# A change to a kernel

A Trainium2 kernel in raw Bass. Each change is traced through the code before it is run; then its result is given, and at the end why.

## The kernel

This version passes the check below. Parts that the changes do not touch are left out, as marked.

~~~python
import concourse.bass as bass
from concourse import mybir
from contextlib import ExitStack
F32 = mybir.dt.float32
F16 = mybir.dt.float16
I32 = mybir.dt.int32
U32 = mybir.dt.uint32
ALU = mybir.AluOpType
ACT = mybir.ActivationFunctionType
AX = mybir.AxisListType.X
P = 128
TAPS = 9
OFFS = 27
OPAD = 32
RB = 4
TILE = 128
MACRO = 4
MPX = TILE * MACRO
CORNERS = 4
PAIR = 2
SLOTS = 3
GN_EPS = 1e-5
BN_EPS = 1e-5
WRANGE = 64.0
GROUP = 8
class Shapes:
    def __init__(self, x):
        self.B, self.C, self.H, self.W = x.shape
        self.KC = self.C // P
        self.HW = self.H * self.W
        self.NB = self.H // RB
        self.BPX = RB * self.W
        self.BT = self.BPX // TILE
        self.NT = self.B * self.HW // TILE
        self.NM = self.NT // MACRO
        self.TH, self.TW = self.H + 1, self.W + 1
# ... lines 37 to 43 stand in the diff
    def __call__(self, instruction):
        self.at += 1
        instruction.then_inc(self.sem, 1)
        self.eng.wait_ge(self.sem, self.at)
class Tools:
    def __init__(self, nc, sh, keep):
        self.nc, self.sh, self.keep = nc, sh, keep
    def sem(self, name):
        return self.keep.enter_context(self.nc.semaphore(name))
    def sb(self, name, shape, dt, stack=None):
        return (stack or self.keep).enter_context(self.nc.sbuf_tensor(name, shape, dt))
    def ps(self, name, shape, dt, stack):
        return stack.enter_context(self.nc.psum_tensor(name, shape, dt))
def open_count(t, K, eng, sem):
    i, K.opened = K.opened, K.opened + 1
    eng.dma_start(K.opening[0:1, i * P:(i + 1) * P], K.dram["ident"][0:1, :]).then_inc(sem, 16)
def newton_rsqrt(dve, link, v, root, out, tmp):
    link(dve.reciprocal(out, root))
    link(dve.tensor_tensor(tmp, out, out, ALU.mult))
    link(dve.tensor_tensor(tmp, tmp, v, ALU.mult))
    link(dve.tensor_scalar(tmp, tmp, -0.5, 1.5, ALU.mult, ALU.add))
    link(dve.tensor_tensor(out, out, tmp, ALU.mult))
def phase_constants(t, K, dram):
    nc, sh = t.nc, t.sh
    loaded, zero_ready, zeroed = t.sem("const_loaded"), t.sem("zero_ready"), t.sem("border_zeroed")
    rows = sh.TH
    with ExitStack() as st:
        zeros = t.sb("zeros", [P, 2 * sh.C], F32, st)
        block = st.enter_context(nc.Block())
        @block.vector
        def _(dve):
            dve.memset(zeros[:, :], 0.0).then_inc(zero_ready, 1)
        @block.sync
        def _(sp):
            n = 0
            for dst, src in ((K.ident, dram["ident"]), (K.gmat, dram["gmat"]), (K.fold, dram["fold"])):
                sp.dma_start(dst[:, :], src).then_inc(loaded, 16)
                n += 16
            sp.wait_ge(zero_ready, 1)
            z = 0
            for b in range(sh.B):
                tab = dram["table"][b * sh.TH * sh.TW:(b + 1) * sh.TH * sh.TW, :].rearrange(
                    "(y x) (s c) -> y x s c", x=sh.TW, c=sh.C)
                for slot, (dy, dx) in enumerate(((0, 0), (1, 0), (0, 1), (1, 1))):
                    sp.dma_start(tab[dy * sh.H, :, slot, :], zeros[0:sh.TW, 0:sh.C]).then_inc(zeroed, 16)
                    sp.dma_start(tab[1 - dy:1 - dy + sh.H, dx * sh.W, slot, :],
                                 zeros[0:sh.H, 0:sh.C]).then_inc(zeroed, 16)
                    z += 32
            sp.wait_ge(loaded, n)
            sp.wait_ge(zeroed, z)
    assert rows <= P
def phase_input_stats(t, K, x):
    nc, sh = t.nc, t.sh
# ... lines 97 to 99 left out
    with ExitStack() as st:
        xin = [t.sb(f"stat_in{i}", [P, sh.CH], F32, st) for i in range(2)]
        block = st.enter_context(nc.Block())
        @block.sync
        def _(sp):
            with sp.Fori(0, sh.B * sh.KC) as bk:
                for c in range(sh.NCH):
                    sp.wait_ge(used, bk * sh.NCH + (c + 1))
                    sp.dma_start(xin[c % 2][:, :], src[bk, :, c * sh.CH:(c + 1) * sh.CH])\
                        .then_inc(loaded[c % 2], 16)
        @block.vector
        def _(dve):
            dve.sem_inc(used, 2)
            with dve.Fori(0, sh.B * sh.KC) as bk:
                for c in range(sh.NCH):
                    dve.wait_ge(loaded[c % 2], bk * (8 * sh.NCH) + 16 * (c // 2 + 1))
                    for j in range(sh.CH // 512):
                        i = dve.bn_stats(K.xstats[:, bk, c * (sh.CH // 512) + j, :],
                                         xin[c % 2][:, j * 512:(j + 1) * 512])
                    i.then_inc(used, 1)
def phase_group_norm(t, K, tag):
    nc, sh = t.nc, t.sh
    n = sh.B * sh.KC
    dve_step = t.sem(f"gn_step{tag}")
# ... lines 124 to 126 left out
    with ExitStack() as st:
# ... lines 128 to 136 left out
        block = st.enter_context(nc.Block())
        @block.vector
        def _(dve):
            link = Link(dve, dve_step)
            for i in range(n):
                link(dve.bn_aggr(mv[:, i, :], K.xstats[:, i, :, :].rearrange("p a b -> p (a b)")))
            dve.tensor_copy(mean[:, :], mv[:, :, 0]).then_inc(mean_ready, 1)
            dve.wait_ge(mean_summed, 1)
            link(dve.tensor_copy(gmean[:, :], ps_mean[:, 0:n]))
            link(dve.tensor_tensor(dev[:, :], mean[:, :], gmean[:, :], ALU.subtract))
            link(dve.tensor_tensor(dev[:, :], dev[:, :], dev[:, :], ALU.mult))
            dve.tensor_tensor(dev[:, :], dev[:, :], mv[:, :, 1], ALU.add).then_inc(var_ready, 1)
            dve.wait_ge(var_summed, 1)
            dve.tensor_scalar(var[:, :], ps_var[:, 0:n], GN_EPS, None, ALU.add).then_inc(root_asked, 1)
            dve.wait_ge(root_done, 1)
            newton_rsqrt(dve, link, var[:, :], root[:, :], K.gscale[:, :], tmp[:, :])
            link(dve.tensor_tensor(tmp[:, :], gmean[:, :], K.gscale[:, :], ALU.mult))
            dve.tensor_scalar(K.gshift[:, :], tmp[:, :], -1.0, None, ALU.mult)
        @block.tensor
        def _(pe):
            pe.wait_ge(mean_ready, 1)
            pe.matmul(ps_mean[:, 0:n], K.gmat[:, :], mean[:, :], start=True, stop=True).then_inc(mean_summed, 1)
            pe.wait_ge(var_ready, 1)
            pe.matmul(ps_var[:, 0:n], K.gmat[:, :], dev[:, :], start=True, stop=True).then_inc(var_summed, 1)
        @block.scalar
        def _(act):
            act.wait_ge(root_asked, 1)
            act.activation(root[:, :], var[:, :], ACT.Sqrt).then_inc(root_done, 1)
def phase_weights(t, K, w, tag):
    nc, sh = t.nc, t.sh
    nd, no = sh.KC * TAPS * sh.C, sh.KC * TAPS * OFFS
    wd_loaded, wo_loaded, small_loaded = (t.sem(f"{n}_loaded{tag}") for n in ("wd", "wo", "small"))
    dve_step = t.sem(f"w_step{tag}")
    max_ready, max_done = t.sem(f"w_max_ready{tag}"), t.sem(f"w_max_done{tag}")
    with ExitStack() as st:
# ... lines 172 to 176 left out
        block = st.enter_context(nc.Block())
        wo3 = wo[:, :].rearrange("p (a o) -> p a o", o=OFFS)
        @block.sync
        def _(sp):
            sp.dma_start(wd[:, :].rearrange("p (k n) -> p k n", k=sh.KC),
                         w["w_dcn"].rearrange("(k p) t o -> p k (t o)", p=P)).then_inc(wd_loaded, 16)
            sp.dma_start(wo[:, :].rearrange("p (k n) -> p k n", k=sh.KC),
                         w["w_off"].rearrange("(k p) t o -> p k (t o)", p=P)).then_inc(wo_loaded, 16)
            for j in range(sh.BT):
                sp.dma_start(K.boff[:, j, :], w["b_off"].rearrange("(a n) -> a n", a=1)
                             .to_broadcast([P, OFFS])).then_inc(small_loaded, 16)
            for i, name in enumerate(K.vec_names):
                sp.dma_start(K.vecs[:, i, :], w[name]).then_inc(small_loaded, 16)
            sp.wait_ge(small_loaded, 16 * (sh.BT + len(K.vec_names)))
        @block.vector
        def _(dve):
            link = Link(dve, dve_step)
# ... lines 194 to 199 left out
            dve.wait_ge(max_done, 1)
            link(dve.tensor_scalar(K.unscale[:, :], gmax[:, :], 1e-30, 1.0 / WRANGE, ALU.max, ALU.mult))
            link(dve.reciprocal(inv[:, :], K.unscale[:, :]))
            link(dve.tensor_scalar(K.woh[:, :, 0:OFFS], wo3, inv[:, 1:2], None, ALU.mult))
            dve.scalar_tensor_tensor(K.wol[:, :, 0:OFFS], wo3, inv[:, 1:2], K.woh[:, :, 0:OFFS],
                                     ALU.mult, ALU.subtract)
            link(dve.tensor_scalar(K.wdh[:, :], wd[:, :], inv[:, 0:1], None, ALU.mult))
            dve.scalar_tensor_tensor(K.wdl[:, :], wd[:, :], inv[:, 0:1], K.wdh[:, :], ALU.mult, ALU.subtract)
        @block.gpsimd
        def _(pool):
            pool.wait_ge(max_ready, 2)
            pool.partition_all_reduce(gmax[:, :], amax[:, :], P, bass.bass_isa.ReduceOp.max).then_inc(max_done, 1)
def phase_prepare(t, K, x, table, tag):
# ... lines 213 to 222 stand in the diff
    conv_done = t.sem(f"off_conv{tag}")
# ... lines 224 to 229 stand in the diff
    with ExitStack() as st:
        raw = [t.sb(f"raw{i}{tag}", [P, KC, HR, W], F32, st) for i in range(2)]
        xn = [t.sb(f"xn{i}{tag}", [P, KC, HR, W], F32, st) for i in range(2)]
        xh = [t.sb(f"xh{i}{tag}", [P, KC, HR, W + 2], F16, st) for i in range(2)]
# ... lines 234 to 258 stand in the diff
            act.sem_inc(om_copied, 2)
            def copy_offsets(n, par):
# ... lines 261 to 269 stand in the diff
                    i = act.activation(xn[par][:, k, lo:hi, :], raw[par][:, k, lo:hi, :], ACT.Identity,
                                       bias=K.gshift[:, bass.ds(b * KC + k, 1)],
                                       scale=K.gscale[:, bass.ds(b * KC + k, 1)])
# ... lines 273 to 278 stand in the diff
                if not top:
# ... lines 280 to 311 stand in the diff
                                          xh[par][:, k, lo:hi, 1:W + 1], ALU.subtract)
                i.then_inc(low_done, 1)
                dve.wait_ge(turned, n + 3)
                dve.wait_ge(written[par], n * 32 + (16 - 32 * par))
# ... lines 316 to 324 stand in the diff
        def _(pe):
            pe.sem_inc(turned, 2)
            pe.sem_inc(conv_done, 2)
            pe.sem_inc(om_turned, 2)
            pe.wait_ge(pads, 1)
            def turn_offsets(n, par):
                pe.wait_ge(om_copied, n + 3)
                pe.wait_ge(om_done, n + 1)
                for j in range(sh.BT):
# ... lines 334 to 350 stand in the diff
                        g = q % 4
                        ky, kx = tap // 3, tap % 3
                        i = pe.matmul(ps_om[par][g * OPAD:(g + 1) * OPAD, 0:sh.BPX],
                                      wt[:, k * TAPS + tap, :],
                                      xt[par][:, k, ky:ky + RB, kx:kx + W],
                                      start=(pas == 0 and q < 4), stop=(pas == 2 and q >= len(terms) - 4))
                i.then_inc(conv_done, 1)
                if bottom:
                    turn_offsets(n, par)
            blocks(pe, turn_and_convolve)
        @block.sync
# ... lines 362 to 368 stand in the diff
                                 .rearrange("r x c -> x r c"), stage[par][:, :, :]).then_inc(written[par], 16)
# ... lines 370 to 421 stand in the diff
    SPI = 2 * TAPS
    gathered = [[t.sem(f"gathered{i}_{j}{tag}") for j in range(MACRO // PAIR)] for i in range(SLOTS)]
    idx_ready = t.sem(f"idx_ready{tag}")
    corner0 = t.sem(f"corner0{tag}")
    mixed = t.sem(f"mixed{tag}")
    sampled = t.sem(f"sampled{tag}")
    turned = t.sem(f"s_turned{tag}")
    high_done = t.sem(f"s_high{tag}")
    low_done = t.sem(f"s_low{tag}")
    convolved = t.sem(f"convolved{tag}")
    evacuated = t.sem(f"evacuated{tag}")
    finished = t.sem(f"finished{tag}")
    stored = [t.sem(f"stored{i}{tag}") for i in range(2)]
    res_loaded = [t.sem(f"res_loaded{i}{tag}") for i in range(2)] if residual is not None else None
    MPI = sh.HW // MPX
    def by_pixel(a):
        return a.rearrange("b (k p) h w -> b p k (h w)", p=P)
    with ExitStack() as st:
        G = [t.sb(f"G{i}{tag}", [P, MACRO, CORNERS * C], F32, st) for i in range(SLOTS)]
        acc = [t.sb(f"acc{i}{tag}", [P, MACRO, C], F32, st) for i in range(2)]
        sh_ = [t.sb(f"samp_h{i}{tag}", [P, KC, MPX], F16, st) for i in range(2)]
        sl_ = [t.sb(f"samp_l{i}{tag}", [P, KC, MPX], F16, st) for i in range(2)]
        outs = [t.sb(f"outs{i}{tag}", [P, KC, MPX], F32, st) for i in range(2)]
        idxs = [t.sb(f"idxs{i}{tag}", [P, MACRO, TAPS], U32, st) for i in range(2)]
        res = [t.sb(f"res{i}{tag}", [P, KC, MPX], F32, st) for i in range(2)] if residual is not None else None
        ps_t = [t.ps(f"ps_t{i}{tag}", [P, KC, MPX], F32, st) for i in range(2)]
        ps_o = [t.ps(f"ps_o{i}{tag}", [P, KC, MPX], F32, st) for i in range(2)]
        block = st.enter_context(nc.Block())
        @block.gpsimd
        def _(pool):
            with pool.Fori(0, sh.NM // 2) as it:
                for s in range(SPI):
                    n, mp, tap, slot = it * SPI + s, s // TAPS, s % TAPS, s % SLOTS
                    if tap == 0:
                        pool.wait_ge(idx_ready, it * 2 + (mp + 1))
                    for j in range(MACRO):
                        if j % PAIR == 0:
                            pool.wait_ge(sampled, n * MACRO + (j + PAIR))
                            pool.nop(nofuse=True)
                        pool.indirect_dma_start(
                            G[slot][:, j, :], None, table,
                            bass.IndirectOffsetOnAxis(idxs[mp][:, j, tap:tap + 1], 0))\
                            .then_inc(gathered[slot][j // PAIR], 16)
        def weight(it, s, j, corner):
            tile = it * (2 * MACRO) + (s // TAPS * MACRO + j)
            return K.wts[:, bass.ds(tile, 1), s % TAPS, corner]
        @block.scalar
        def _(act):
            act.sem_inc(evacuated, 2)
            def high(it, s):
                n, par = it * SPI + s, s % 2
                act.wait_ge(turned, n + 3)
                act.wait_ge(convolved, n + 1)
                act.activation(sh_[par][:, :, :], ps_t[par][:, :, :], ACT.Copy).then_inc(high_done, 1)
            def evacuate(it, mp):
                m = it * 2 + mp
                act.wait_ge(convolved, it * SPI + (mp + 1) * TAPS + 2)
# ... lines 479 to 488 left out
            with act.Fori(0, sh.NM // 2) as it:
                for s in range(SPI):
                    n, slot, par = it * SPI + s, s % SLOTS, s % 2
                    act.wait_ge(turned, n + 1)
# ... lines 493 to 506 left out
        def _(dve):
            dve.sem_inc(sampled, SLOTS * MACRO)
            dve.sem_inc(low_done, 2)
            dve.sem_inc(finished, 2)
            def stage_rows(tile, mp):
                dve.tensor_copy(idxs[mp][:, :, :], K.idx[:, tile, :]).then_inc(idx_ready, 1)
            def low(it, s):
                n, par = it * SPI + s, s % 2
                dve.wait_ge(high_done, n + 1)
                dve.tensor_tensor(sl_[par][:, :, :], ps_t[par][:, :, :], sh_[par][:, :, :], ALU.subtract)\
                    .then_inc(low_done, 1)
# ... lines 518 to 528 left out
            with dve.Fori(0, sh.NM // 2) as it:
                for s in range(SPI):
                    n, slot, par = it * SPI + s, s % SLOTS, s % 2
                    if s % TAPS == 0:
                        dve.wait_ge(sampled, (n + SLOTS) * MACRO)
                        stage_rows(bass.ds(it * (2 * MACRO) + (s // TAPS + 1) * MACRO, MACRO),
                                   (s // TAPS + 1) % 2)
                    for pair in range(MACRO // PAIR):
                        for corner in range(1, CORNERS):
                            for half in range(PAIR):
                                j = pair * PAIR + half
                                if corner == 1:
                                    dve.wait_ge(corner0, n * MACRO + j + 1)
                                else:
                                    dve.wait_ge(mixed, (n * (MACRO // PAIR) + pair) * (2 * PAIR)
                                                + ((corner - 2) * PAIR + half + 1))
                                dve.scalar_tensor_tensor(
                                    acc[par][:, j, :], G[slot][:, j, corner * C:(corner + 1) * C],
                                    weight(it, s, j, corner), acc[par][:, j, :], ALU.mult, ALU.add)\
                                    .then_inc(sampled if corner == CORNERS - 1 else mixed, 1)
# ... lines 549 to 555 left out
        def _(pe):
            pe.sem_inc(turned, 2)
            pe.sem_inc(convolved, 2)
            def turn(it, s):
                n, par = it * SPI + s, s % 2
                pe.wait_ge(sampled, (n + 1 + SLOTS) * MACRO)
                pe.wait_ge(low_done, n + 1)
# ... lines 563 to 566 left out
                i.then_inc(turned, 1)
            def convolve(it, s):
                n, par, mp, tap = it * SPI + s, s % 2, s // TAPS, s % TAPS
                pe.wait_ge(low_done, n + 3)
                if tap == 0:
                    pe.wait_ge(evacuated, it * 2 + (mp + 1))
                for o in range(KC):
                    for k in range(KC):
                        at = (k * TAPS + tap) * C + o * P
# ... lines 576 to 587 left out
        def _(sp):
            for mp in range(2):
                open_count(t, K, sp, stored[mp])
            with sp.Fori(0, sh.B) as b:
                with sp.Fori(0, MPI // 2) as q:
                    for mp in range(2) if residual is not None else ():
                        sp.wait_ge(finished, b * MPI + q * 2 + (mp + 1))
# ... lines 595 to 597 left out
                    for mp in range(2):
                        sp.wait_ge(evacuated if residual is None else finished, b * MPI + q * 2 + (mp + 3))
                        sp.dma_start(by_pixel(dst)[b, :, :, bass.ds(q * (2 * MPX) + mp * MPX, MPX)],
                                     outs[mp][:, :, :]).then_inc(stored[mp], 16)
            for mp in range(2):
                sp.wait_ge(stored[mp], 16 * (sh.NM // 2) + 16)
def phase_out_scale(t, K, running, tag):
    nc, sh = t.nc, t.sh
    v = {name: K.vecs[:, i, :] for i, name in enumerate(K.vec_names)}
    un = K.unscale[:, 0:1]
    dve_step = t.sem(f"os_step{tag}")
    root_asked, root_done = t.sem(f"os_root_asked{tag}"), t.sem(f"os_root_done{tag}")
    with ExitStack() as st:
# ... lines 611 to 614 left out
        block = st.enter_context(nc.Block())
        @block.vector
        def _(dve):
            link = Link(dve, dve_step)
            if not running:
                link(dve.memset(tmp[:, :], 1.0))
                dve.tensor_scalar(K.oscale[:, :], tmp[:, :], un, None, ALU.mult)
                dve.tensor_copy(K.oshift[:, :], v["b_dcn"])
                return
            dve.tensor_scalar(var[:, :], v["bn_var"], BN_EPS, None, ALU.add).then_inc(root_asked, 1)
            dve.wait_ge(root_done, 1)
            newton_rsqrt(dve, link, var[:, :], root[:, :], inv[:, :], tmp[:, :])
            link(dve.tensor_tensor(inv[:, :], inv[:, :], v["gamma"], ALU.mult))
            dve.tensor_scalar(K.oscale[:, :], inv[:, :], un, None, ALU.mult)
            link(dve.tensor_tensor(tmp[:, :], v["b_dcn"], v["bn_mean"], ALU.subtract))
            link(dve.tensor_tensor(tmp[:, :], tmp[:, :], inv[:, :], ALU.mult))
            dve.tensor_tensor(K.oshift[:, :], tmp[:, :], v["beta"], ALU.add)
        @block.scalar
        def _(act):
            if running:
                act.wait_ge(root_asked, 1)
                act.activation(root[:, :], var[:, :], ACT.Sqrt).then_inc(root_done, 1)
def phase_batch_norm(t, K, tag):
    nc, sh = t.nc, t.sh
    v = {name: K.vecs[:, i, :] for i, name in enumerate(K.vec_names)}
    dve_step = t.sem(f"bn_step{tag}")
    root_asked, root_done = t.sem(f"bn_root_asked{tag}"), t.sem(f"bn_root_done{tag}")
    with ExitStack() as st:
# ... lines 643 to 646 left out
        block = st.enter_context(nc.Block())
        @block.vector
        def _(dve):
            link = Link(dve, dve_step)
            for k in range(sh.KC):
                link(dve.bn_aggr(mv[:, k, :], K.ystats[:, k, :, :].rearrange("p a b -> p (a b)")))
            dve.tensor_scalar(var[:, :], mv[:, :, 1], BN_EPS, None, ALU.add).then_inc(root_asked, 1)
            dve.wait_ge(root_done, 1)
            newton_rsqrt(dve, link, var[:, :], root[:, :], K.bscale[:, :], tmp[:, :])
            link(dve.tensor_tensor(K.bscale[:, :], K.bscale[:, :], v["gamma"], ALU.mult))
            link(dve.tensor_tensor(tmp[:, :], mv[:, :, 0], K.bscale[:, :], ALU.mult))
            dve.tensor_tensor(K.bshift[:, :], v["beta"], tmp[:, :], ALU.subtract)
        @block.scalar
        def _(act):
            act.wait_ge(root_asked, 1)
            act.activation(root[:, :], var[:, :], ACT.Sqrt).then_inc(root_done, 1)
def phase_residual(t, K, x, y, dst, tag):
    nc, sh = t.nc, t.sh
    loaded = [t.sem(f"r_loaded{i}{tag}") for i in range(2)]
    relued = t.sem(f"r_relued{tag}")
    done = t.sem(f"r_done{tag}")
    stored = [t.sem(f"r_stored{i}{tag}") for i in range(2)]
    view = {n: a.rearrange("b (k p) h w -> b k p (h w)", p=P) for n, a in (("x", x), ("y", y), ("d", dst))}
    per = sh.KC * sh.NCH
    with ExitStack() as st:
# ... lines 672 to 674 left out
        block = st.enter_context(nc.Block())
        @block.sync
        def _(sp):
            with sp.Fori(0, sh.B) as b:
                for k in range(sh.KC):
                    for c in range(sh.NCH):
                        i, px = c % 2, slice(c * sh.CH, (c + 1) * sh.CH)
                        sp.wait_ge(done, b * per + (k * sh.NCH + c + 1))
                        sp.dma_start(yb[i][:, :], view["y"][b, k, :, px]).then_inc(loaded[i], 16)
                        sp.dma_start(xb[i][:, :], view["x"][b, k, :, px]).then_inc(loaded[i], 16)
        @block.scalar
        def _(act):
            with act.Fori(0, sh.B) as b:
                for k in range(sh.KC):
                    for c in range(sh.NCH):
                        i = c % 2
                        act.wait_ge(loaded[i], b * (per * 16) + (k * sh.NCH + c - i) * 16 + 32)
                        act.activation(yb[i][:, :], yb[i][:, :], ACT.Relu, bias=K.bshift[:, k:k + 1],
                                       scale=K.bscale[:, k:k + 1]).then_inc(relued, 1)
        @block.vector
        def _(dve):
            dve.sem_inc(done, 2)
            with dve.Fori(0, sh.B) as b:
                for k in range(sh.KC):
                    for c in range(sh.NCH):
                        i, n = c % 2, b * per + k * sh.NCH + c
                        dve.wait_ge(relued, n + 1)
                        dve.wait_ge(stored[i], b * (per * 8) + ((k * sh.NCH + c - i) * 8 + 16))
                        dve.tensor_tensor(ob[i][:, :], yb[i][:, :], xb[i][:, :], ALU.add).then_inc(done, 1)
                        dve.wait_ge(done, n + 3)
                        for j in range(sh.CH // 512):
                            q = dve.bn_stats(K.xstats[:, bass.ds(b * sh.KC + k, 1), c * (sh.CH // 512) + j, :],
                                             ob[i][:, j * 512:(j + 1) * 512])
                        q.then_inc(K.counted, 1)
        @block.gpsimd
        def _(pool):
            for i in range(2):
                open_count(t, K, pool, stored[i])
            with pool.Fori(0, sh.B) as b:
                for k in range(sh.KC):
                    for c in range(sh.NCH):
                        i, n, px = c % 2, b * per + k * sh.NCH + c, slice(c * sh.CH, (c + 1) * sh.CH)
                        pool.wait_ge(K.counted, n + 1)
                        pool.dma_start(view["d"][b, k, :, px], ob[i][:, :]).then_inc(stored[i], 16)
            for i in range(2):
                pool.wait_ge(stored[i], 8 * sh.B * per + 16)
class Kept:
    pass
def deformable_net(nc, x, layers, consts, out):
    sh = Shapes(x)
    KC, C = sh.KC, sh.C
    with ExitStack() as keep:
        t = Tools(nc, sh, keep)
        K = Kept()
        K.ident = t.sb("ident", [P, P], F32)
        K.gmat = t.sb("gmat", [P, P], F32)
        K.fold = t.sb("fold", [P, OPAD], F32)
        K.xstats = t.sb("xstats", [P, sh.B * KC, sh.HW // 512, 6], F32)
        K.ystats = t.sb("ystats", [P, KC, sh.NM, 6], F32)
        K.gscale = t.sb("gscale", [P, sh.B * KC], F32)
        K.gshift = t.sb("gshift", [P, sh.B * KC], F32)
        K.oscale = t.sb("oscale", [P, KC], F32)
        K.oshift = t.sb("oshift", [P, KC], F32)
        K.bscale = t.sb("bscale", [P, KC], F32)
        K.bshift = t.sb("bshift", [P, KC], F32)
        K.unscale = t.sb("unscale", [P, 2], F32)
        K.vecs = t.sb("vecs", [P, 5, KC], F32)
        K.boff = t.sb("boff", [P, sh.BT, OFFS], F32)
        K.wdh = t.sb("wdh", [P, KC * TAPS * C], F16)
# ... lines 744 to 750 stand in the diff
        K.counted = t.sem("counted")
        table = nc.dram_tensor("table", [sh.B * sh.TH * sh.TW, CORNERS * C], F32).ap()
        y = nc.dram_tensor("conv_out", [sh.B, C, sh.H, sh.W], F32).ap()
        x1 = nc.dram_tensor("layer_out", [sh.B, C, sh.H, sh.W], F32).ap()
        dram = dict(consts, table=table)
        K.dram = dram
        phase_constants(t, K, dram)
        phase_input_stats(t, K, x)
        for layer, w in enumerate(layers):
            tag = f"_{layer}"
            src = x if layer == 0 else x1
            running = "bn_var" in w
            K.vec_names = [n for n in ("b_dcn", "gamma", "beta", "bn_mean", "bn_var") if n in w]
            phase_group_norm(t, K, tag)
# ... lines 765 to 771 stand in the diff
                phase_sample(t, K, table, y, None, tag)
                phase_batch_norm(t, K, tag)
                phase_residual(t, K, src, y, x1, tag)
def kernel(**inputs):
    import numpy as np
    import concourse.bacc as bacc
    from concourse.bass_utils import run_bass_kernel_spmd
    x = np.ascontiguousarray(inputs["x"])
    B, C, H, W = x.shape
    arrays = {"x": x}
    for layer in range(2):
        pre = f"L{layer}_conv_"
        for name in ("w_off", "b_off", "w_dcn", "b_dcn", "gamma", "beta") + (("bn_mean", "bn_var") if layer else ()):
            a = np.asarray(inputs[pre + name])
            if name.startswith("w_"):
                a = a.reshape(a.shape[0], C, TAPS).transpose(1, 2, 0)
            elif name != "b_off":
                a = a.reshape(C // P, P).T
            arrays[f"l{layer}_{name}"] = np.ascontiguousarray(a)
# ... lines 791 to 798 stand in the diff
    arrays["fold"] = (chan[:, None] % OPAD == np.arange(OPAD)[None, :]).astype(np.float32)
    nc = bacc.Bacc("TRN2", target_bir_lowering=False, num_devices=1)
    aps = {name: nc.dram_tensor(f"in_{name}", a.shape, mybir.dt.from_np(a.dtype), kind="ExternalInput").ap()
# ... lines 802 to 808 stand in the diff
~~~

## The check

Each version is built for the chip and then run in the instruction-level simulator with its race detector on. The run must end, and the outputs must be finite and agree with the reference within bounds. A version can fail by a data race, a semaphore race, a deadlock, NaN or inf, wrong values, a read of memory that it has not written, or a refusal by the build. The simulator fills memory that was never written with NaN and refuses most reads of bytes that still belong to an earlier tile.

## Change 1, to the kernel above

~~~diff
--- before.py
+++ after.py
@@ -37,7 +37,7 @@
         self.CH = 1536 if self.HW % 3072 == 0 else 512
         self.NCH = self.HW // self.CH
         assert self.NB % 2 == 0 and self.NM % 2 == 0 and self.NCH % 2 == 0
-        assert self.HW % MPX == 0 and self.BPX % TILE == 0 and self.W + 2 <= P
+        assert self.H == self.W and self.HW % MPX == 0 and self.BPX % TILE == 0 and self.W + 2 <= P
 class Link:
     def __init__(self, eng, sem):
         self.eng, self.sem, self.at = eng, sem, 0
@@ -213,10 +213,14 @@
     nc, sh = t.nc, t.sh
     NB, W, KC = sh.NB, sh.W, sh.KC
     HR = RB + 2
+    PT = 2 * sh.BT
+    CHAIN = 10
     raw_loaded = [t.sem(f"raw_loaded{i}{tag}") for i in range(2)]
     normed = t.sem(f"normed{tag}")
     high_done = t.sem(f"high_done{tag}")
     low_done = t.sem(f"low_done{tag}")
+    row_carried = t.sem(f"row_carried{tag}")
+    halo_carried = t.sem(f"halo_carried{tag}")
     turned = t.sem(f"turned{tag}")
     staged = t.sem(f"staged{tag}")
     written = [t.sem(f"tab_written{i}{tag}") for i in range(2)]
@@ -224,6 +228,9 @@
     om_copied = t.sem(f"om_copied{tag}")
     om_turned = t.sem(f"om_turned{tag}")
     om_done = t.sem(f"om_done{tag}")
+    mask_done = t.sem(f"mask_done{tag}")
+    coords = t.sem(f"coords{tag}")
+    base_loaded = t.sem(f"base_loaded{tag}")
     pads = t.sem(f"pads{tag}")
     xsrc = x.rearrange("b (k p) h w -> b p k (h w)", p=P)
     tab = table.rearrange("(b y x) (s c) -> b y x s c", y=sh.TH, x=sh.TW, c=sh.C)
@@ -234,25 +241,60 @@
         xl = [t.sb(f"xl{i}{tag}", [P, KC, HR, W + 2], F16, st) for i in range(2)]
         stage = [t.sb(f"stage{i}{tag}", [W, RB, sh.C], F32, st) for i in range(2)]
         om_sb = [t.sb(f"om_sb{i}{tag}", [P, sh.BPX], F32, st) for i in range(2)]
+        base = t.sb(f"base{tag}", [P, sh.NT, 2 * TAPS], F32, st)
+        row_base = t.sb(f"row_base{tag}", [P, sh.NT, TAPS], F32, st)
+        om = t.sb(f"om{tag}", [P, PT, OFFS], F32, st)
+        mask = t.sb(f"mask{tag}", [P, PT, TAPS], F32, st)
+        pos = t.sb(f"pos{tag}", [P, PT, 2 * TAPS], F32, st)
+        whole = t.sb(f"whole{tag}", [P, PT, 2 * TAPS], I32, st)
+        up = t.sb(f"up{tag}", [P, PT, 2 * TAPS], F32, st)
+        low = t.sb(f"low{tag}", [P, PT, 2 * TAPS], F32, st)
+        above = t.sb(f"above{tag}", [P, PT, 2 * TAPS], F32, st)
+        below = t.sb(f"below{tag}", [P, PT, 2 * TAPS], F32, st)
+        above_m = t.sb(f"above_m{tag}", [P, PT, TAPS], F32, st)
+        below_m = t.sb(f"below_m{tag}", [P, PT, TAPS], F32, st)
+        row = t.sb(f"row{tag}", [P, PT, TAPS], F32, st)
         ps_x = [t.ps(f"ps_x{i}{tag}", [P, RB * sh.C], F32, st) for i in range(2)]
         ps_om = [t.ps(f"ps_om{i}{tag}", [P, 512], F32, st) for i in range(2)]
         ps_ot = [t.ps(f"ps_ot{i}{tag}", [P, 512], F32, st) for i in range(2)]
         block = st.enter_context(nc.Block())
         def blocks(eng, body):
             with eng.Fori(0, sh.B) as b:
-                body(b * NB, b, 0, 0, 1, HR, True, False)
+                body(b * NB, b, 0, 0, 1, HR, True, False, None)
                 with eng.Fori(0, NB // 2 - 1) as q:
-                    for e in (1, 2):
-                        body(b * NB + q * 2 + e, b, q * 2 + e, e % 2, 0, HR, False, False)
-                body(b * NB + (NB - 1), b, NB - 1, 1, 0, HR - 1, False, True)
+                    body(b * NB + q * 2 + 1, b, q * 2 + 1, 1, 2, HR, False, False, None)
+                    body(b * NB + q * 2 + 2, b, q * 2 + 2, 0, 2, HR, False, False, b * (NB // 2) + q)
+                body(b * NB + (NB - 1), b, NB - 1, 1, 2, HR - 1, False, True, b * (NB // 2) + (NB // 2 - 1))
         @block.gpsimd
         def _(pool):
-            def load(n, b, r, par, lo, hi, top, bottom):
+            pool.sem_inc(row_carried, 2)
+            pool.sem_inc(halo_carried, 2)
+            def load_and_carry(n, b, r, par, lo, hi, top, bottom, pair):
                 pool.wait_ge(normed, n + 1)
                 pool.dma_start(raw[par][:, :, lo:hi, :].rearrange("p k r w -> p k (r w)"),
                                xsrc[b, :, :, bass.ds(r * (RB * W) + (lo - 1) * W, (hi - lo) * W)])\
                     .then_inc(raw_loaded[par], 16)
-            blocks(pool, load)
+                pool.wait_ge(turned, n + 1)
+                pool.wait_ge(low_done, n + 1)
+                pool.wait_ge(conv_done, n + 1)
+                pool.wait_ge(halo_carried, n + 2)
+                if top:
+                    pool.sem_inc(row_carried, 1)
+                    pool.memset(xh[par][:, :, 0:1, :], 0.0)
+                    pool.memset(xl[par][:, :, 0:1, :], 0.0).then_inc(halo_carried, 1)
+                    return
+                pool.wait_ge(normed, n + 2)
+                pool.nop(nofuse=True)
+                pool.tensor_copy(xn[par][:, :, 1:2, :], xn[1 - par][:, :, HR - 1:HR, :]).then_inc(row_carried, 1)
+                if bottom:
+                    pool.memset(xh[par][:, :, HR - 1:HR, :], 0.0)
+                    pool.memset(xl[par][:, :, HR - 1:HR, :], 0.0)
+                pool.wait_ge(low_done, n + 2)
+                pool.nop(nofuse=True)
+                pool.tensor_copy(xh[par][:, :, 0:2, :], xh[1 - par][:, :, HR - 2:HR, :])
+                pool.tensor_copy(xl[par][:, :, 0:2, :], xl[1 - par][:, :, HR - 2:HR, :]).then_inc(halo_carried, 1)
+            pool.wait_ge(pads, 1)
+            blocks(pool, load_and_carry)
         @block.scalar
         def _(act):
             act.sem_inc(normed, 2)
@@ -261,9 +303,10 @@
                 act.wait_ge(conv_done, n + 3)
                 act.wait_ge(om_turned, n + 1)
                 act.activation(om_sb[par][:, :], ps_om[par][:, 0:sh.BPX], ACT.Copy).then_inc(om_copied, 1)
-            def norm(n, b, r, par, lo, hi, top, bottom):
+            def norm(n, b, r, par, lo, hi, top, bottom, pair):
                 act.wait_ge(raw_loaded[par], n * 8 + (16 - 8 * par))
                 act.wait_ge(turned, n + 1)
+                act.wait_ge(row_carried, n + 2)
                 act.wait_ge(low_done, n + 1)
                 act.nop(nofuse=True)
                 for k in range(KC):
@@ -273,6 +316,7 @@
                 i.then_inc(normed, 1)
                 act.wait_ge(normed, n + 3)
                 act.wait_ge(conv_done, n + 1)
+                act.wait_ge(halo_carried, n + 2)
                 for k in range(KC):
                     i = act.activation(xh[par][:, k, lo:hi, 1:W + 1], xn[par][:, k, lo:hi, :], ACT.Copy)
                 i.then_inc(high_done, 1)
@@ -280,32 +324,61 @@
                     copy_offsets(n - 1, 1 - par)
                 if bottom:
                     copy_offsets(n, par)
+                if pair is not None:
+                    act.wait_ge(om_done, n + (3 if bottom else 2))
+                    act.wait_ge(coords, (pair + 1) * CHAIN)
+                    act.activation(mask[:, :, :], om[:, :, 2 * TAPS:3 * TAPS], ACT.Sigmoid).then_inc(mask_done, 1)
             blocks(act, norm)
         @block.vector
         def _(dve):
             dve.sem_inc(low_done, 2)
             dve.sem_inc(staged, 2)
             dve.sem_inc(om_done, 2)
+            dve.sem_inc(coords, CHAIN)
             for par in range(2):
                 for buf in (xh[par], xl[par]):
                     dve.memset(buf[:, :, :, 0:1], 0.0)
                     i = dve.memset(buf[:, :, :, W + 1:W + 2], 0.0)
             i.then_inc(pads, 1)
-            dve.wait_ge(pads, 1)
-            def store_offsets(n, b, r, par):
+            dve.memset(K.idx[:, sh.NT:sh.NT + MACRO, :], 0)
+            dve.wait_ge(base_loaded, 32)
+            def store_offsets(n, par):
                 dve.wait_ge(om_turned, n + 3)
                 dve.scalar_tensor_tensor(
-                    K.om[:, bass.ds(b * (sh.HW // TILE) + r * sh.BT, sh.BT), :],
+                    om[:, par * sh.BT:(par + 1) * sh.BT, :],
                     ps_ot[par][:, 0:sh.BT * OPAD].rearrange("p (t o) -> p t o", o=OPAD)[:, :, 0:OFFS],
                     K.unscale[:, 1:2], K.boff[:, :, :], ALU.mult, ALU.add).then_inc(om_done, 1)
-            def split_and_stage(n, b, r, par, lo, hi, top, bottom):
+            def coordinates(n, pair):
+                done = [0]
+                def link(instruction):
+                    done[0] += 1
+                    instruction.then_inc(coords, 1)
+                    dve.wait_ge(coords, pair * CHAIN + (CHAIN + done[0]))
+                tiles = bass.ds(pair * PT, PT)
+                ys, xs = slice(0, 2 * TAPS, 2), slice(1, 2 * TAPS, 2)
+                dve.wait_ge(om_done, n + 3)
+                link(dve.tensor_tensor(pos[:, :, :], om[:, :, 0:2 * TAPS], base[:, tiles, :], ALU.add))
+                link(dve.tensor_scalar(pos[:, :, :], pos[:, :, :], -1.0, float(sh.H), ALU.max, ALU.min))
+                link(dve.tensor_copy(whole[:, :, :], pos[:, :, :]))
+                link(dve.tensor_tensor(up[:, :, :], whole[:, :, :], pos[:, :, :], ALU.is_gt))
+                link(dve.tensor_tensor(low[:, :, :], whole[:, :, :], up[:, :, :], ALU.subtract))
+                link(dve.tensor_scalar(low[:, :, :], low[:, :, :], float(sh.H - 1), None, ALU.min))
+                link(dve.tensor_tensor(above[:, :, :], pos[:, :, :], low[:, :, :], ALU.subtract))
+                dve.scalar_tensor_tensor(row[:, :, :], low[:, :, ys], float(sh.TW), low[:, :, xs],
+                                         ALU.mult, ALU.add)
+                link(dve.tensor_scalar(below[:, :, :], above[:, :, :], -1.0, 1.0, ALU.mult, ALU.add))
+                dve.tensor_tensor(K.idx[:, tiles, :], row[:, :, :], row_base[:, tiles, :], ALU.add)
+                dve.wait_ge(mask_done, pair + 1)
+                dve.tensor_tensor(below_m[:, :, :], below[:, :, ys], mask[:, :, :], ALU.mult)
+                link(dve.tensor_tensor(above_m[:, :, :], above[:, :, ys], mask[:, :, :], ALU.mult))
+                for corner, (wy, wx) in enumerate(((below_m, below), (above_m, below), (below_m, above),
+                                                   (above_m, above))):
+                    i = dve.tensor_tensor(K.wts[:, tiles, :, corner], wy[:, :, :], wx[:, :, xs], ALU.mult)
+                link(i)
+                assert done[0] == CHAIN
+            def split_and_stage(n, b, r, par, lo, hi, top, bottom, pair):
                 dve.wait_ge(conv_done, n + 1)
-                if top:
-                    dve.memset(xh[par][:, :, 0:1, :], 0.0)
-                    dve.memset(xl[par][:, :, 0:1, :], 0.0)
-                if bottom:
-                    dve.memset(xh[par][:, :, HR - 1:HR, :], 0.0)
-                    dve.memset(xl[par][:, :, HR - 1:HR, :], 0.0)
+                dve.wait_ge(halo_carried, n + 2)
                 dve.wait_ge(high_done, n + 1)
                 for k in range(KC):
                     i = dve.tensor_tensor(xl[par][:, k, lo:hi, 1:W + 1], xn[par][:, k, lo:hi, :],
@@ -316,9 +389,11 @@
                 dve.tensor_copy(stage[par][:, :, :].rearrange("w r c -> w (r c)"), ps_x[par][0:W, :])\
                     .then_inc(staged, 1)
                 if not top:
-                    store_offsets(n - 1, b, r - 1, 1 - par)
+                    store_offsets(n - 1, 1 - par)
                 if bottom:
-                    store_offsets(n, b, r, par)
+                    store_offsets(n, par)
+                if pair is not None:
+                    coordinates(n if bottom else n - 1, pair)
             blocks(dve, split_and_stage)
         terms = [(k, tap) for k in range(KC) for tap in range(TAPS)]
         @block.tensor
@@ -334,17 +409,19 @@
                     i = pe.matmul(ps_ot[par][:, j * OPAD:(j + 1) * OPAD], om_sb[par][:, j * TILE:(j + 1) * TILE],
                                   K.fold[:, :], start=True, stop=True)
                 i.then_inc(om_turned, 1)
-            def turn_and_convolve(n, b, r, par, lo, hi, top, bottom):
+            def turn_and_convolve(n, b, r, par, lo, hi, top, bottom, pair):
                 pe.wait_ge(normed, n + 3)
+                pe.wait_ge(row_carried, n + 3)
                 pe.wait_ge(staged, n + 1)
-                for row in range(RB):
+                for row_ in range(RB):
                     for k in range(KC):
-                        at = row * sh.C + k * P
-                        i = pe.transpose(ps_x[par][0:W, at:at + P], xn[par][:, k, 1 + row, :], K.ident[:, :])
+                        at = row_ * sh.C + k * P
+                        i = pe.transpose(ps_x[par][0:W, at:at + P], xn[par][:, k, 1 + row_, :], K.ident[:, :])
                 i.then_inc(turned, 1)
                 if not top:
                     turn_offsets(n - 1, 1 - par)
                 pe.wait_ge(low_done, n + 3)
+                pe.wait_ge(halo_carried, n + 3)
                 pe.wait_ge(om_copied, n + 1)
                 for pas, (wt, xt) in enumerate(((K.woh, xh), (K.wol, xh), (K.woh, xl))):
                     for q, (k, tap) in enumerate(terms):
@@ -362,7 +439,9 @@
         def _(sp):
             for par in range(2):
                 open_count(t, K, sp, written[par])
-            def write(n, b, r, par, lo, hi, top, bottom):
+            for dst, name in ((base, "base"), (row_base, "row_base")):
+                sp.dma_start(dst[:, :, :].rearrange("p t k -> p (t k)"), K.dram[name]).then_inc(base_loaded, 16)
+            def write(n, b, r, par, lo, hi, top, bottom, pair):
                 sp.wait_ge(staged, n + 3)
                 for slot, (dy, dx) in enumerate(((0, 0), (1, 0), (0, 1), (1, 1))):
                     sp.dma_start(tab[b, bass.ds(r * RB + (1 - dy), RB), 1 - dx:1 - dx + W, slot, :]
@@ -370,52 +449,6 @@
             blocks(sp, write)
             for par in range(2):
                 sp.wait_ge(written[par], 32 * sh.B * NB + 16)
-def phase_coordinates(t, K, dram, tag):
-    nc, sh = t.nc, t.sh
-    base_loaded = t.sem(f"base_loaded{tag}")
-    mask_done = t.sem(f"mask_done{tag}")
-    dve_step = t.sem(f"co_step{tag}")
-    with ExitStack() as st:
-        def plane(name, dt=F32):
-            return t.sb(name + tag, [P, sh.NT, TAPS], dt, st)[:, :, :]
-        base = {c: plane(f"base_{c}") for c in "yx"}
-        low = {c: plane(f"low_{c}") for c in "yx"}
-        above = {c: plane(f"above_{c}") for c in "yx"}
-        below = {c: plane(f"below_{c}") for c in "yx"}
-        whole, mask = plane("whole", I32), plane("mask")
-        block = st.enter_context(nc.Block())
-        @block.sync
-        def _(sp):
-            for c in "yx":
-                sp.dma_start(base[c].rearrange("p t k -> p (t k)"), dram["base_" + c]).then_inc(base_loaded, 16)
-        @block.scalar
-        def _(act):
-            act.activation(mask, K.om[:, :, 18:27], ACT.Sigmoid).then_inc(mask_done, 1)
-        @block.vector
-        def _(dve):
-            link = Link(dve, dve_step)
-            dve.wait_ge(base_loaded, 32)
-            for c, size, first in (("y", sh.H, 0), ("x", sh.W, 1)):
-                link(dve.tensor_tensor(above[c], K.om[:, :, first:18:2], base[c], ALU.add))
-                link(dve.tensor_scalar(above[c], above[c], -1.0, float(size), ALU.max, ALU.min))
-                link(dve.tensor_copy(whole, above[c]))
-                link(dve.tensor_copy(low[c], whole))
-                link(dve.tensor_tensor(below[c], low[c], above[c], ALU.is_gt))
-                link(dve.tensor_tensor(low[c], low[c], below[c], ALU.subtract))
-                link(dve.tensor_scalar(low[c], low[c], float(size - 1), None, ALU.min))
-                link(dve.tensor_tensor(above[c], above[c], low[c], ALU.subtract))
-                link(dve.tensor_scalar(below[c], above[c], -1.0, 1.0, ALU.mult, ALU.add))
-            dve.wait_ge(mask_done, 1)
-            link(dve.tensor_tensor(below["y"], below["y"], mask, ALU.mult))
-            link(dve.tensor_tensor(above["y"], above["y"], mask, ALU.mult))
-            for corner, (wy, wx) in enumerate(((below, below), (above, below), (below, above), (above, above))):
-                dve.tensor_tensor(K.wts[:, :, :, corner], wy["y"], wx["x"], ALU.mult)
-            link(dve.scalar_tensor_tensor(low["y"], low["y"], float(sh.TW), low["x"], ALU.mult, ALU.add))
-            per = sh.NT // sh.B
-            for b in range(sh.B):
-                dve.tensor_scalar(K.idx[:, b * per:(b + 1) * per, :], low["y"][:, b * per:(b + 1) * per, :],
-                                  float(b * sh.TH * sh.TW + sh.TW + 1), None, ALU.add)
-            dve.memset(K.idx[:, sh.NT:sh.NT + MACRO, :], 0)
 def phase_sample(t, K, table, dst, residual, tag):
     nc, sh = t.nc, t.sh
     KC, C = sh.KC, sh.C
@@ -744,7 +777,6 @@
         K.wdl = t.sb("wdl", [P, KC * TAPS * C], F16)
         K.woh = t.sb("woh", [P, KC * TAPS, OPAD], F16)
         K.wol = t.sb("wol", [P, KC * TAPS, OPAD], F16)
-        K.om = t.sb("om", [P, sh.NT, OFFS], F32)
         K.wts = t.sb("wts", [P, sh.NT, TAPS, CORNERS], F32)
         K.idx = t.sb("idx", [P, sh.NT + MACRO, TAPS], U32)
         K.opening, K.opened = t.sb("opening", [1, 10 * P], F32), 0
@@ -765,7 +797,6 @@
             phase_weights(t, K, w, tag)
             phase_out_scale(t, K, running, tag)
             phase_prepare(t, K, src, table, tag)
-            phase_coordinates(t, K, dram, tag)
             if running:
                 phase_sample(t, K, table, out, src, tag)
             else:
@@ -791,8 +822,10 @@
     NT = B * H * W // TILE
     lane, tile, tap = np.arange(P)[:, None, None], np.arange(NT)[None, :, None], np.arange(TAPS)[None, None, :]
     pixel = (tile * TILE + lane) % (H * W)
-    arrays["base_y"] = (pixel // W - 1 + tap // 3).astype(np.float32).reshape(P, NT * TAPS)
-    arrays["base_x"] = (pixel % W - 1 + tap % 3).astype(np.float32).reshape(P, NT * TAPS)
+    where = np.stack([pixel // W - 1 + tap // 3, pixel % W - 1 + tap % 3], axis=-1)
+    arrays["base"] = where.astype(np.float32).reshape(P, NT * TAPS * 2)
+    first = tile * TILE // (H * W) * ((H + 1) * (W + 1)) + (W + 1) + 1
+    arrays["row_base"] = np.broadcast_to(first, (P, NT, TAPS)).astype(np.float32).reshape(P, NT * TAPS)
     chan = np.arange(P)
     arrays["ident"] = np.eye(P, dtype=np.float32)
     arrays["gmat"] = ((chan[:, None] // GROUP == chan[None, :] // GROUP) / np.float32(GROUP)).astype(np.float32)
@@ -802,7 +835,7 @@
            for name, a in arrays.items()}
     out = nc.dram_tensor("out", x.shape, F32, kind="ExternalOutput").ap()
     layers = [{name[3:]: ap for name, ap in aps.items() if name.startswith(f"l{layer}_")} for layer in range(2)]
-    consts = {name: aps[name] for name in ("base_y", "base_x", "ident", "gmat", "fold")}
+    consts = {name: aps[name] for name in ("base", "row_base", "ident", "gmat", "fold")}
     deformable_net(nc, aps["x"], layers, consts, out)
     r = run_bass_kernel_spmd(nc, [{f"in_{name}": a for name, a in arrays.items()}], core_ids=[0])
     return r.results[0]["out"]
~~~

### Trace

1. Hunks in order.
 - Shapes: adds `H == W`.
 - `phase_prepare` head: `PT = 2*BT`, `CHAIN = 10`, semaphores `row_carried`, `halo_carried`, `mask_done`, `coords`, `base_loaded`.
 - Buffers: `base`, `row_base`, and pair-sized `om`, `mask`, `pos`, `whole`, `up`, `low`, `above`, `below`, `above_m`, `below_m`, `row`.
 - `blocks`: `lo` becomes 2 outside the top block, plus a `pair` argument.
 - GpSimd: carries `xn` row 1 and `xh`/`xl` rows 0:2, and does the border memsets.
 - ScalarE: two new waits and the Sigmoid.
 - VectorE: coordinates inside the loop; border memsets and its `pads` wait removed.
 - PE: waits on both carries. SP: loads the bases.
 - `phase_coordinates` and `K.om` removed; host builds `base` and `row_base`.

2. Row geometry. `HR = 6`; index i of block r is image row 4r-1+i. Block r-1 index 5 is row 4r, which is block r index 1, as `xn[par][:, :, 1:2, :]` takes it. Block r-1 indices 4,5 are rows 4r-1 and 4r, which are block r indices 0,1. The load offset `r*(RB*W) + (lo-1)*W` with `lo = 2` is row 4r+1, index 2. Top fills 1..5 plus zero row 0; bottom fills 2..4 plus carried 0,1 and zero row 5. Index 0 of `xn` is unwritten, but transposes read `1 + row_`, 1..4, and subtracts read `lo:hi`. Every read row is written.

3. Is the `xn` carry ordered? `normed` starts at 2, so `normed >= n+2` means norm n-1 finished, covering the source row. Before overwriting `xn[par]` row 1, GpSimd waits `turned >= n+1` and `low_done >= n+1`: transpose and subtract n-2 finished, and that subtract had waited for the F16 copy. PE reads after `row_carried >= n+3`. ScalarE rewrites source row 5 in norm n only after `row_carried >= n+2`, carry n-1. For n=0 that is 2, met by the initial increment; for n=1 it is 3, met by the top's `sem_inc`; for n=2 it is 4, the copy of block 1.

4. Could the top's sequencer-side `pool.sem_inc(row_carried, 1)` overtake the bottom copy of the previous image? It follows `pool.wait_ge(halo_carried, n + 2)`, satisfied only by completion of halo n-1, a later GpSimd instruction than that copy. Each Q7 core runs its shares in order and completion needs all eight, so the row copy is finished. The count is unambiguous.

5. The halo. `low_done >= n+2` is subtract n-1, after which `xh` and `xl` rows 4,5 exist. Destination rows 0:2 had reader conv n-2, covered by `conv_done >= n+1`. ScalarE writes `xh[par]` rows 2.. after `conv_done >= n+1` and `halo_carried >= n+2`, so the carry n-1 that read rows 4,5 of that buffer is over. VectorE has the same two waits before writing `xl`. PE convolves after `halo_carried >= n+3`. The Trainium skill's GPSIMD page warns that consecutive Pool instructions do not order cores against each other; here source and destination share partitions, and dependent carries are separated by the `halo_carried` self-wait anyway.

6. Border bytes. The bottom's row-5 memsets precede its final `halo_carried` increment. The next ScalarE write to that row of the same parity is at n+2, behind `halo_carried >= n+4`. The copies cover columns 0 and W+1, zeroed by VectorE before `pads`; GpSimd waits `pads`. VectorE and ScalarE write columns 1:W+1 only, so removing VectorE's `pads` wait exposes no overlap.

7. Is there a cycle? Load n follows halo n-1, which needs subtract n-2; norm n needs load n. Row n needs norm n-1, and transpose n needs norm n and row n. Halo n needs subtract n-1; conv n needs halo n. Subtract n needs halo n-1 and high n. Each dependency goes to a strictly earlier stage. At bottom, conv n waits only for `om_copied >= n+1` (copy n-2), ScalarE copies n-1 then n, and PE turns n after conv n. This closes too.

8. Pair work. At r=2 `pair` is 0 and stores of blocks 0 and 1 have run: store n-1 brings `om_done` to n+2, exactly ScalarE's value; at bottom it is n+3. In VectorE the argument n-1 (or n) gives `om_done >= n+2` (or n+3). The count is NB/2-1 loop pairs plus the bottom, so tiles `pair*PT` cover NT. PE's offset turn n-1 has what it needs: ScalarE issues `copy_offsets(n - 1, ...)` before the Sigmoid wait.

9. Links by hand: pos add 1, clamp 2, `whole` 3, `up` 4, `low` 5, min 6, `above` 7, `below` 8, `above_m` 9, last weight 10. The assert holds. `row` is unlinked but precedes `below`, whose completion on the FIFO VectorE queue is awaited before `row` is read; `below_m` likewise precedes `above_m`. `coords` starts at 10, so ScalarE's `(pair + 1) * CHAIN` is the end of the previous pair: `mask` is no longer read. The next `om` store follows `mask_done >= pair+1`, so Sigmoid has read `om`.

10. Operands. `whole` is int32 next to fp32 in `is_gt` and `subtract`. The Trainium skill says VectorE computes in fp32 and converts integer operands; values lie in -1..H, exact. GpSimd touches only SBUF. Stepped `ys`/`xs` slices and `wts` steps stay inside partitions. ScalarE's Sigmoid is an ordinary activation; SBUF inputs all start at partition 0.

11. Values. `stack(axis=-1)` interleaves y,x per tap, matching offset channels `first:18:2` of the removed code. `row_base` is image·TH·TW + (W+1)+1, equal to the removed `b*TH*TW + TW + 1`. Clamping x by H needs the new square assert. The assert is satisfied only for square inputs, and the printed lines do not state the shape; the 1536 chunk suits 96×96. Floor, weights and mask keep the old formulas.

12. Initialisation and space. SP loads `base` and `row_base`, VectorE waits `base_loaded >= 32`. Tail `idx` memset is kept. Bases take (18+9)·4 = 108 bytes per tile, the same as `K.om` did; pair scratch is PT·171·4 bytes, 4104 at BT=3. The removed coordinate phase held ten NT planes, and sampling loses `K.om`, so growth is confined to this phase. PSUM is unchanged.

13. No fault remains. The riskiest new access is the GpSimd read of `xh`/`xl` rows 4:6 against their reuse two blocks later; `act.wait_ge(halo_carried, n + 2)` and its VectorE twin close it for the writes of ScalarE and VectorE. Residual doubts are the unseen square shape and builder acceptance of mixed int32/fp32 operands. The forecast is a pass.

Verdict before the run: it passes the check (chance of passing: 84 in 100).

### Result

The version passed the check.

## Why change 1 passed

A near version failed with a data race:

~~~text
RaceCondition: Single-core race (core 0)
WRITE(xh1_0) without proper synchronization with prior op READ(xh1_0) which is Pool instruction #96, but this WRITE is only synchronized with Pool instructions through #93.
Prior Instruction I-530 :  PL TensorCopy out=[dt.float16@xh0_0_set:[[1176, 128], [588, 2], [1, 196]]] in=[dt.float16@xh1_0_set+392:[[1176, 128], [588, 2], [1, 196]]] 
Current Instruction I-550 :  PL Memset out=[dt.float16@xh1_0_set+490:[[1176, 128], [588, 2], [1, 98]]] mode=Const constant=0 
~~~

From that version to this one:

~~~diff
--- before.py
+++ after.py
@@ -278,4 +278,5 @@
                 pool.wait_ge(low_done, n + 1)
                 pool.wait_ge(conv_done, n + 1)
+                pool.wait_ge(halo_carried, n + 2)
                 if top:
                     pool.sem_inc(row_carried, 1)
~~~

The easiest place to break is the bottom block. Its `pool.memset(xh[par][:, :, HR - 1:HR, :], 0.0)` clears row 5 of `xh1`, which the previous block's halo copy read as `xh[1 - par][:, :, HR - 2:HR, :]`. The message names this pair: TensorCopy I-530 reads `xh1_0_set+392` (4·98, rows 4 and 5), and Memset I-550 writes `+490` (5·98, row 5).

The near version lacks only `pool.wait_ge(halo_carried, n + 2)`. Its other waits do not cover that read: `conv_done >= n + 1` proves conv n-2, which needs only halo n-2; `low_done >= n + 1` proves subtract n-2; and `normed >= n + 2` proves norm n-1, which, through the wait of high n-2 before it on ScalarE, proves only halo n-3.

With the wait, the initial 2 plus one increment per block makes `n + 2` mean that halo n-1 is complete. The increment sits on the `xl` copy, issued after the `xh` copy. The deciding rule, from the message, is that program order between two Pool instructions does not count as synchronization; a wait on the earlier work's completion does. The Trainium skill's GPSIMD page likewise says that consecutive Pool instructions are no barrier between Q7 cores. What the near version does on a chip was not run.

The trace in hindsight. The forecast was right. Steps 4, 5 and 6 carried it: step 4 quoted the added wait and step 5 named a self-wait between dependent carries, though step 6 tested the bottom memset against later ScalarE writes, never against halo n-1's read of row 5.

Step 7 is false: "conv n waits only for `om_copied >= n+1` (copy n-2)". At bottom PE runs `turn_offsets(n - 1, 1 - par)` first, whose wait is `om_copied >= n + 2`, copy n-1. ScalarE issues that copy after high n and it needs conv n-1, so no cycle follows.

The pass settles both of step 13's doubts: the square assert and the mixed int32/fp32 operands.

To carry over. When halo rows are carried between alternating buffers on GpSimd, check each border memset against the previous block's copy that read the same row, and look for a wait on the completion of that copy or of a later GpSimd copy (here `halo_carried`, on the `xl` copy), or for an explicit drain, since waits on other engines may prove only the block before it.
